# A change to a kernel

A Trainium2 kernel in raw Bass. Each change is traced through the code before it is run; then its result is given, and at the end why.

## The inputs

The reference program's inputs, by name, type and shape:

~~~text
x: float32 [8, 256, 32, 32]
L0_conv_ln_g: float32 [12, 256]
L0_conv_ln_b: float32 [12, 256]
L0_conv_proj_w: float32 [12, 256, 256]
L0_conv_proj_b: float32 [12, 256]
L0_conv_convf_w: float32 [12, 256, 256]
L0_conv_convf_b: float32 [12, 256]
L0_conv_convb_w: float32 [12, 256, 256]
L0_conv_convb_b: float32 [12, 256]
L0_conv_dbc_w: float32 [12, 64, 256]
L0_conv_dtp_w: float32 [12, 256, 32]
L0_conv_dtp_b: float32 [12, 256]
L0_conv_A_log: float32 [12, 256, 16]
L0_conv_D_param: float32 [12, 256]
~~~

## The kernel

This version passes the check below. Parts that the changes do not touch are left out, as marked.

~~~python
from contextlib import ExitStack
import concourse.bass as bass
from concourse import mybir
from concourse.alu_op_type import AluOpType as ALU
ACT = mybir.ActivationFunctionType
F32 = mybir.dt.float32
BF16 = mybir.dt.bfloat16
P = 128
HALF = 512
EPS = 1e-5
TABLES = "natural_log_exp_and_others"
def conv_seq_kernel(nc, x, ln_g, ln_b, proj_w, proj_b, convf_w, convf_b, convb_w, convb_b,
                    dbc_w, dtp_w, dtp_b, A_log, D_param, out):
    LAYERS, D = ln_g.shape
    NB, _, HH, WW = x.shape
    T = HH * WW
    DT = D // P
    NH = T // HALF
    RANK = dtp_w.shape[2]
    NS = A_log.shape[2]
    BC = 2 * NS
# ... lines 22 to 27 stand in the diff
    SEED = 8
    LAG0, LAG_LEAST, LAG_MOST = 5, 2, 5
    FIRST = 6
    PARTS = 6
# ... lines 32 to 38 stand in the diff
    G_, B_, PB_, CFB_, CBB_, DTB_, DP_ = range(N_VEC)
    RAW_DMAS = 4 + 1 + 1 + N_VEC
    x_d = x.rearrange("b (c p) h w -> b p c (h w)", p=P)
    out_d = out.rearrange("b (c p) h w -> b p c (h w)", p=P)
    with ExitStack() as ctx:
        def sb(name, shape, dt=F32):
# ... lines 45 to 52 stand in the diff
        delta0 = sb("delta0", [P, DT, T])
        u0 = sb("u0", [P, DT, T])
        parts0 = sb("parts0", [P, T], BF16)
        delta1 = [sb(f"delta1_{s}", [P, DT, T]) for s in range(2)]
        u1 = [sb(f"u1_{s}", [P, DT, T]) for s in range(2)]
        parts1 = [sb(f"parts1_{s}", [P, T], BF16) for s in range(2)]
        a_step = [sb(f"a_step{s}", [P, DT, NS]) for s in range(2)]
        tmp = sb("tmp", [P, DT, T])
        xp = sb("xp", [P, DT, T])
        pre = sb("pre", [P, DT, T])
        xf = sb("xf", [P, DT, T])
        dbc = sb("dbc", [P, T])
        def delta_of(d, s):
            return delta1[s] if d else delta0
        def u_of(d, s):
            return u1[s] if d else u0
        def parts_of(d, s):
            return parts1[s] if d else parts0
        def xs_of(d, s):
            return w[s] if d else xf
        dA = [sb(f"dA{i}", [P, T]) for i in range(NDA)]
        ring = [sb(f"ring{i}", [P, T]) for i in range(NR)]
        c_sb = [sb(f"c{i}", [P, T]) for i in range(NC)]
        raw_w = sb("raw_w", [P, DT, D])
        raw_dbc = sb("raw_dbc", [P, D])
        raw_dtp = sb("raw_dtp", [P, DT, P])
        raw_vec = sb("raw_vec", [P, N_VEC, DT])
        raw_a = sb("raw_a", [P, DT, NS])
        wt = [sb(f"wt{i}", [P, DT, D]) for i in range(3)]
        wt_dbc = sb("wt_dbc", [P, 2 * DT, P])
        vec = sb("vec", [P, N_VEC, DT])
# ... lines 84 to 90 stand in the diff
        c_rows = nc.dram_tensor("c_rows", (2, DIRS, NS, T), F32, kind="Internal").ap()
        consts_clear = sem("consts_clear")
        consts_ready = sem("consts_ready")
        raw_loaded = sem("raw_loaded")
        square_loaded = sem("square_loaded")
        vec_copied = sem("vec_copied")
        turned = sem("turned")
        turned_out = sem("turned_out")
        bias_sum = sem("bias_sum")
        bias_ready = sem("bias_ready")
        a_exp = sem("a_exp")
        a_neg = sem("a_neg")
# ... lines 103 to 114 left out
        conv_ready = sem("conv_ready")
        conv_out = sem("conv_out")
        abs_done = sem("abs_done")
        exp_done = sem("exp_done")
        ln_done = sem("ln_done")
# ... lines 120 to 122 left out
        xs_ready = sem("xs_ready")
        dbc_ready = sem("dbc_ready")
        dbc_out = sem("dbc_out")
        dtp_ready = sem("dtp_ready")
        dtp_out = sem("dtp_out")
        hi_ready = sem("hi_ready")
        rest_ready = sem("rest_ready")
        mid_ready = sem("mid_ready")
        parts_ready = sem("parts_ready")
        delta_ready = sem("delta_ready")
        u_ready = sem("u_ready")
        diag_ready = sem("diag_ready")
        skip_summed = sem("skip_summed")
        w_loaded = sem("w_loaded")
        a_ready = sem("a_ready")
        gated = sem("gated")
        out_ready = sem("out_ready")
        da_ready = sem("da_ready")
        v_ready = sem("v_ready")
        h_ready = sem("h_ready")
        p_ready = sem("p_ready")
        summed = sem("summed")
        b_ready = sem("b_ready")
        c_stored = sem("c_stored")
        c_loaded = [sem(f"c_loaded{i}") for i in range(NC)]
        def tiles(it, k):
            return it * TILES + (SEED + k)
        CHAINS = 5
        conv_chain = [1, 3]
        delta_chain = [2, 4]
        layers_steps = [(e, h) for h in range(NH) for e in range(DT)]
        def half(h):
            return slice(h * HALF, (h + 1) * HALF)
        def early(it, n):
            return isinstance(it, int) and it < n
        block = ctx.enter_context(nc.Block())
        def run_layers(weights, slots, prepare, begin, tail, load_raw, e, first=FIRST):
            def no_weights(part):
                pass
            def turn(it, s, more, next_weights=no_weights):
                slots(it, s, first, TILES, more > 0, no_weights)
                if more:
                    slots(it + 1, 1 - s, 0, first, more > 1, next_weights)
                else:
                    tail(it, s)
            load_raw(0)
            for part in range(PARTS):
                weights(part, 0, 0)
            for k in range(TILES):
                prepare(k, 0, 0)
            begin()
            slots(0, 0, 0, first, True, no_weights)
            with e.Fori(0, LAYERS - 1) as layer:
                load_raw(layer + 1)
                with e.Fori(0, NB // 2 - 1) as pair:
                    it = layer * NB + pair * 2
                    turn(it, 0, 2)
                    turn(it + 1, 1, 2)
                it = layer * NB + (NB - 2)
                turn(it, 0, 2, lambda part: weights(part, layer + 1, it + 2))
                turn(it + 1, 1, 2)
            last = (LAYERS - 1) * NB
            with e.Fori(0, NB // 2 - 1) as pair:
                it = pair * 2 + last
                turn(it, 0, 2)
                turn(it + 1, 1, 2)
            turn(last + NB - 2, 0, 1)
            turn(last + NB - 1, 1, 0)
        def nothing(*_):
# ... lines 192 to 201 stand in the diff
            def load_w(it, src, s, b):
                sp.wait_ge(skip_summed, it * (DIRS * DT) + DIRS * DT)
                sp.dma_start(w[s][:], src[b]).then_inc(w_loaded, 16)
            def store(it, s, b):
                sp.wait_ge(out_ready, it + 1)
# ... lines 207 to 221 stand in the diff
                step(b, b, x_d, x_d if b < NB - 1 else out_d)
            with sp.Fori(1, LAYERS - 1) as layer:
                for b in range(NB):
                    step(layer * NB + b, b, out_d, out_d)
            last = (LAYERS - 1) * NB
            for b in range(NB):
                step(last + b, b, out_d, out_d, b < NB - 1)
            store(last + NB - 1, 1, NB - 1)
            sp.wait_ge(stored, 16 * (last + NB))
        @block.gpsimd
        def _(pool):
            nc.gpsimd.memset(ident[:], 0.0).then_inc(consts_clear, 1)
            nc.gpsimd.memset(select[:], 0.0).then_inc(consts_clear, 1)
            nc.gpsimd.memset(raw_dtp[:], 0.0).then_inc(consts_ready, 1)
            nc.gpsimd.memset(mean_w[:], 1.0 / D).then_inc(consts_ready, 1)
            nc.gpsimd.memset(eps[:], EPS).then_inc(consts_ready, 1)
            pool.wait_ge(consts_clear, 2)
            nc.gpsimd.affine_select(out=ident[:], in_=ident[:], compare_op=ALU.not_equal, fill=1.0,
                                    base=0, pattern=[[-1, P]], channel_multiplier=1).then_inc(consts_ready, 1)
            for part in range(3):
                pool.wait_ge(consts_clear, 2 + part)
                nc.gpsimd.affine_select(out=select[:], in_=select[:], compare_op=ALU.not_equal, fill=1.0,
                                        base=-BC * part, pattern=[[-1, NS], [0, P]],
                                        channel_multiplier=1).then_inc(consts_clear, 1)
            pool.wait_ge(consts_clear, 5)
# ... lines 247 to 286 stand in the diff
                for k in range(k0, k1):
                    product(it, k, s)
                    if k == FIRST - 1 and not early(it, 1):
                        finish(it - 1, 1 - s)
                    if more:
                        prepare(k, it + 1, 1 - s)
            run_layers(nothing, slots, prepare, nothing, finish, nothing, pool)
        @block.scalar
        def _(act):
            nc.scalar.preload_act_table_set(TABLES)
            act.sem_inc(da_ready, SEED)
            act.wait_ge(consts_ready, 5)
# ... lines 299 to 301 left out
            def load_raw(layer):
# ... lines 303 to 314 left out
                for i, vd in enumerate((ln_g, ln_b, proj_b, convf_b, convb_b, dtp_b, D_param)):
                    act.dma_start(raw_vec[:, i, :], vd[one].rearrange("o (c p) -> p (o c)", p=P),
                                  allow_slow_non_contiguous=True).then_inc(raw_loaded, 16)
            def weights(part, layer, n):
                one = slice(layer, layer + 1) if isinstance(layer, int) else bass.ds(layer, 1)
                def copy_turned(j):
                    act.wait_ge(turned, layer * 4 + (j + 1))
                    if j in (0, 2):
                        load_square(j // 2 + 1, one)
                    dst = (wt[0], wt_dbc, wt[1], wt[2])[j]
                    nc.scalar.copy(dst[:].rearrange("p c d -> p (c d)"), bank[j % 2][:]).then_inc(turned_out, 1)
                if part == 0:
                    act.wait_ge(raw_loaded, (layer + 1) * (16 * RAW_DMAS))
                    act.wait_ge(a_ready, n)
                    nc.scalar.activation(a_cur[:], raw_a[:], ACT.Exp).then_inc(a_exp, 1)
                for j in range(4):
                    if part == ACT_TURNED[j]:
                        copy_turned(j)
                if part == PARTS - 1:
# ... lines 334 to 344 stand in the diff
            def abs_exp(chain, n, src):
                nc.scalar.activation(tmp[:], src[:], ACT.Abs).then_inc(abs_done, 1)
                act.wait_ge(abs_done, n * CHAINS + (chain + 1))
                nc.scalar.activation(tmp[:], tmp[:], ACT.Exp, scale=-1.0).then_inc(exp_done, 1)
            def log1p(chain, n):
# ... lines 350 to 427 stand in the diff
                act.wait_ge(delta_ready, n * 2)
                th = tmp[:, 0, half(h)]
                nc.scalar.activation(th, bank[h][:], ACT.Ln, bias=eps[:, 0:1]).then_inc(logvar, 1)
                act.wait_ge(logvar, n * 2 + (h + 1))
                nc.scalar.activation(th, th, ACT.Exp, scale=-0.5).then_inc(rstd_ready, 1)
            def slots(it, s, k0, k1, more, weights):
                for k in range(k0, k1):
                    tile_exp(it, k, s)
                    weights(k - AHEAD)
                    if more:
                        prepare(k - AHEAD, it + 1, 1 - s)
            run_layers(weights, slots, prepare, nothing, nothing, load_raw, act, FIRST + AHEAD)
        @block.tensor
        def _(pe):
            pe.sem_inc(summed, SEED)
            pe.wait_ge(consts_ready, 5)
            def weights(part, layer, n):
                for j in range(4):
                    if part != PE_TURNS[j]:
                        continue
                    if j == 0:
                        pe.wait_ge(raw_loaded, (layer + 1) * (16 * RAW_DMAS))
                        pe.wait_ge(dtp_out, n * (2 * FILLS))
                    if j > 1:
                        pe.wait_ge(turned_out, layer * 4 + (j - 1))
                    if j != 1:
                        pe.wait_ge(square_loaded, layer * 48 + (0, 0, 1, 2)[j] * 16 + 16)
                    for q in range(4):
                        if j != 1:
                            src = raw_w[:, q % DT, (q // DT) * P:(q // DT + 1) * P]
                        else:
                            src = raw_dbc[:, q * P:(q + 1) * P] if q < DT else raw_dtp[:, q - DT, :]
                        mm = pe.transpose(bank[j % 2][:, q * P:(q + 1) * P], src, ident[:])
                    mm.then_inc(turned, 1)
                if part == PE_BIAS:
                    pe.wait_ge(turned_out, layer * 4 + 3)
                    pe.wait_ge(vec_copied, layer + 1)
                    for e in range(DT):
                        for c in range(DT):
                            mm = pe.matmul(bank[0][:, e:e + 1], wt[0][:, c, e * P:(e + 1) * P],
                                           vec[:, B_, c:c + 1], start=(c == 0), stop=(c == DT - 1))
                    mm.then_inc(bias_sum, 1)
                if part == PARTS - 1:
# ... lines 471 to 498 stand in the diff
                for c in range(DT):
                    mm = pe.matmul(dst[:], lhs(c), rhs[:, c, half(h)], start=(c == 0), stop=(c == DT - 1))
# ... lines 501 to 556 stand in the diff
                for t in range(k - lag[k - 1], k - lag[k] + 1):
                    if t >= 0:
                        add_up(it, t)
                    elif not early(it, 1):
# ... lines 561 to 582 stand in the diff
            dve.sem_inc(h_ready, SEED)
            def weights(part, layer, n):
                if part == 0:
                    dve.wait_ge(raw_loaded, (layer + 1) * (16 * RAW_DMAS))
                    dve.wait_ge(delta_ready, n * 2)
                    dve.wait_ge(diag_ready, n * DT)
                    nc.vector.tensor_copy(vec[:], raw_vec[:]).then_inc(vec_copied, 1)
                    dve.wait_ge(a_exp, layer + 1)
                    nc.vector.tensor_scalar(a_cur[:], a_cur[:], -1.0, None, ALU.mult).then_inc(a_neg, 1)
                if part == PARTS - 1:
                    dve.wait_ge(bias_sum, layer + 1)
                    dve.wait_ge(vec_copied, layer + 1)
                    nc.vector.tensor_tensor(pbias[:], bank[0][:, 0:DT], vec[:, PB_, :], ALU.add).then_inc(bias_ready, 1)
                    for c in range(DT):
# ... lines 597 to 666 stand in the diff
def kernel(**inputs):
    import numpy as _np
    import concourse.bacc as _bacc
    from concourse import mybir as _mybir
    from concourse.bass_utils import run_bass_kernel_spmd as _run
    nc = _bacc.Bacc("TRN2", target_bir_lowering=False, num_devices=1)
    arrays, args = {}, []
    for name in _INS:
        a = _np.ascontiguousarray(inputs[name])
        arrays[f"in_{name}_dram"] = a
        args.append(nc.dram_tensor(f"in_{name}_dram", a.shape, _mybir.dt.from_np(a.dtype), kind="ExternalInput").ap())
    for i, (shape, dtype) in enumerate(_OUTS):
        dt = _mybir.dt.from_np(_np.dtype(dtype))
        args.append(nc.dram_tensor(f"out_{i}_dram", shape, dt, kind="ExternalOutput").ap())
# ... lines 681 to 684 left out
~~~

## The check

Each version is built for the chip and then run in the instruction-level simulator with its race detector on. The run must end, and the outputs must be finite and agree with the reference within bounds. A version can fail by a data race, a semaphore race, a deadlock, NaN or inf, wrong values, a read of memory that it has not written, or a refusal by the build. The simulator fills memory that was never written with NaN and refuses most reads of bytes that still belong to an earlier tile.

## Change 1, to the kernel above

~~~diff
--- before.py
+++ after.py
@@ -22,6 +22,7 @@
     DIRS = 2
     GROUPS = DIRS * NS
     TILES = GROUPS * DT
+    HALF_TILES = TILES // DT
     FILLS = DT * NH
     assert DT == 2 and NH == 2 and BC == 32 and RANK == 32 and NB % 2 == 0
     NDA, NR, NC = 4, 8, 4
@@ -32,7 +33,17 @@
     PE_TURNS = (0, 1, 3, 4)
     ACT_TURNED = (0, 1, 3, 5)
     PE_BIAS = 4
-    CONV_AT = ((19, 20, 22, 24), (43, 44, 45, 46))
+    DIR_OF = (1, 0)
+    MEAN_AT, CENTRE_AT, SQUARE_AT = (5, 7), (8, 10), (10, 12)
+    VAR_AT, RSTD_AT, NORM_AT, PROJ_AT = (11, 13), (12, 14), (13, 15), 14
+    GATE_ABS, GATE_LN, GATE_MIN, GATE_EXP, GATE_MUL = 19, 20, 22, 23, 24
+    CONV_AT = ((19, 20, 22, 24), (41, 42, 43, 44))
+    XS_EXP, XS_LN, XS_AT = (26, 45), (27, 46), (30, 48)
+    DBC_AT, DTP_AT = (31, 49), (33, 51)
+    REST_AT, MID_AT, PARTS_AT = (35, 53), (37, 55), (38, 56)
+    DELTA_EXP, DELTA_LN, DELTA_AT, U_AT = (39, 55), (40, 56), (41, 58), (41, 59)
+    DIAG_AT, A_STEP_AT = 39, 57
+    SKIPS = ((8, 9), (39, 40))
     FINISH = 2
     AHEAD = 3
     N_VEC = 7
@@ -45,8 +56,8 @@
             return ctx.enter_context(nc.sbuf_tensor(name, shape, dt))
         def sem(name):
             return ctx.enter_context(nc.semaphore(name))
-        y = ctx.enter_context(nc.psum_tensor("y", [P, DT, T], F32))
-        b_rep = ctx.enter_context(nc.psum_tensor("b_rep", [P, T], F32))
+        y = ctx.enter_context(nc.psum_tensor("y", [P, T], F32))
+        bv = [ctx.enter_context(nc.psum_tensor(f"bv{i}", [P, T], F32)) for i in range(2)]
         bank = [ctx.enter_context(nc.psum_tensor(f"bank{i}", [P, HALF], F32)) for i in range(2)]
         w = [sb(f"w{s}", [P, DT, T]) for s in range(2)]
         z = [sb(f"z{s}", [P, DT, T]) for s in range(2)]
@@ -84,7 +95,7 @@
         pbias = sb("pbias", [P, DT])
         a_cur = sb("a_cur", [P, DT, NS])
         ident = sb("ident", [P, P])
-        diag_d = sb("diag_d", [P, DT, P])
+        diag_d = [sb(f"diag_d{s}", [P, DT, P]) for s in range(2)]
         mean_w = sb("mean_w", [P, P])
         select = sb("select", [P, NS, P], BF16)
         eps = sb("eps", [P, 1])
@@ -192,10 +203,11 @@
             pass
         @block.sync
         def _(sp):
-            def load_c(it, g, s):
-                sp.wait_ge(p_ready, tiles(it, DT * (g + 1 - NC)))
-                sp.dma_start(c_sb[g % NC][:], c_rows[s, g // NS, g % NS:g % NS + 1, :].to_broadcast([P, T])
-                             ).then_inc(c_loaded[g % NC], 16)
+            def load_c(it, k, s):
+                sp.wait_ge(p_ready, tiles(it, k + 1 - NC))
+                d, n = (k // NS) % DIRS, k % NS
+                sp.dma_start(c_sb[k % NC][:], c_rows[s, d, n:n + 1, :].to_broadcast([P, T])
+                             ).then_inc(c_loaded[k % NC], 16)
             def load_x(n, src, b):
                 sp.wait_ge(delta_ready, n * 2)
                 sp.dma_start(pre[:], src[b]).then_inc(x_loaded, 16)
@@ -207,15 +219,14 @@
                 sp.dma_start(out_d[b], z[s][:]).then_inc(stored, 16)
             def step(it, b, src, next_src, more=True):
                 s = b % 2
-                for g in range(GROUPS):
-                    if early(it, 1) and g % NS == 0:
-                        sp.wait_ge(c_stored, 16 * (g // NS + 1))
-                    load_c(it, g, s)
-                    if g == 3 and more:
+                sp.wait_ge(c_stored, it * 32 + 32)
+                for k in range(TILES):
+                    load_c(it, k, s)
+                    if k == 3 and more:
                         load_x(it + 1, next_src, (b + 1) % NB)
-                    if g == 7 and not early(it, 1):
+                    if k == 11 and not early(it, 1):
                         store(it - 1, 1 - s, (b - 1) % NB)
-                    if g == 24:
+                    if k == 50:
                         load_w(it, src, s, b)
             load_x(0, x_d, 0)
             for b in range(NB):
@@ -247,40 +258,37 @@
             pool.sem_inc(consts_ready, 1)
             pool.sem_inc(p_ready, SEED)
             def product(it, k, s):
-                g = k // DT
                 pool.wait_ge(h_ready, tiles(it, k + 1))
-                pool.wait_ge(c_loaded[g % NC], it * (16 * GROUPS // NC) + (16 * (g // NC) + 16))
-                nc.gpsimd.tensor_tensor(ring[k % NR][:], ring[k % NR][:], c_sb[g % NC][:],
+                pool.wait_ge(c_loaded[k % NC], it * (16 * TILES // NC) + (16 * (k // NC) + 16))
+                nc.gpsimd.tensor_tensor(ring[k % NR][:], ring[k % NR][:], c_sb[k % NC][:],
                                         ALU.mult).then_inc(p_ready, 1)
             def prepare(k, n, s):
                 for h in range(NH):
-                    if k == 13 + 2 * h:
+                    if k == NORM_AT[h]:
                         pool.wait_ge(rstd_ready, n * 2 + (h + 1))
                         pool.wait_ge(centred, n * 2 + (h + 1))
                         wh = w[s][:, :, half(h)]
                         nc.gpsimd.tensor_tensor(wh, wh, tmp[:, 0:1, half(h)].to_broadcast([P, DT, HALF]),
                                                 ALU.mult).then_inc(normed, 1)
-                if k == 24:
+                if k == GATE_MUL:
                     pool.wait_ge(gate_sig, n + 1)
                     if not early(n, 2):
                         pool.wait_ge(stored, (n - 1) * 16)
                     nc.gpsimd.tensor_tensor(z[s][:], xp[:], tmp[:], ALU.mult).then_inc(gate_ready, 1)
-                for d in range(DIRS):
+                for j, d in enumerate(DIR_OF):
                     ps = parts_of(d, s)
-                    if k == (45, 63)[d]:
-                        pool.wait_ge(c_stored, n * 32 + (16 * d + 16))
-                    if k == (35, 55)[d]:
-                        pool.wait_ge(hi_ready, n * 2 + (d + 1))
-                        pool.wait_ge(xs_ready, n * 2 + (d + 1))
+                    if k == REST_AT[j]:
+                        pool.wait_ge(hi_ready, n * 2 + (j + 1))
+                        pool.wait_ge(xs_ready, n * 2 + (j + 1))
                         nc.gpsimd.tensor_tensor(tmp[:, 0, :], dbc[:], ps[:], ALU.subtract).then_inc(rest_ready, 1)
-                    if k == (43, 63)[d]:
-                        pool.wait_ge(delta_ready, n * 2 + (d + 1))
+                    if k == U_AT[j]:
+                        pool.wait_ge(delta_ready, n * 2 + (j + 1))
                         if d == 0 and not early(n, 1):
-                            pool.wait_ge(v_ready, tiles(n - 1, TILES // 2))
+                            pool.wait_ge(v_ready, tiles(n - 1, TILES - NS))
                         nc.gpsimd.tensor_tensor(u_of(d, s)[:], delta_of(d, s)[:], xs_of(d, s)[:],
                                                 ALU.mult).then_inc(u_ready, 1)
             def finish(it, s):
-                pool.wait_ge(gated, it + 1)
+                pool.wait_ge(gated, it * DT + DT)
                 pool.wait_ge(w_loaded, it * 16 + 16)
                 nc.gpsimd.tensor_tensor(z[s][:], z[s][:], w[s][:], ALU.add).then_inc(out_ready, 1)
             def slots(it, s, k0, k1, more, weights):
@@ -334,11 +342,10 @@
                     act.wait_ge(vec_copied, layer + 1)
                     act.wait_ge(bias_ready, layer + 1)
             def tile_exp(it, k, s):
-                d, n, c = k // (NS * DT), (k // DT) % NS, k % DT
+                c, d, n = k // HALF_TILES, (k // NS) % DIRS, k % NS
                 if k == 0:
                     act.wait_ge(a_ready, it + 1)
-                if k % (TILES // 2) == 0:
-                    act.wait_ge(delta_ready, it * 2 + (d + 1))
+                    act.wait_ge(delta_ready, it * 2 + 2)
                 act.wait_ge(h_ready, tiles(it, k + 1 - NDA))
                 nc.scalar.activation(dA[k % NDA][:], delta_of(d, s)[:, c, :], ACT.Exp,
                                      scale=a_step[s][:, c, n:n + 1]).then_inc(da_ready, 1)
@@ -350,78 +357,81 @@
                 act.wait_ge(exp_done, n * CHAINS + (chain + 1))
                 nc.scalar.activation(tmp[:], tmp[:], ACT.Ln, bias=1.0).then_inc(ln_done, 1)
             def prepare(k, n, s):
-                if k in (12, 14):
-                    rstd(n, (k - 12) // 2)
                 for h in range(NH):
-                    if k == 10 + 2 * h:
+                    if k == RSTD_AT[h]:
+                        rstd(n, h)
+                    if k == SQUARE_AT[h]:
                         act.wait_ge(centred, n * 2 + (h + 1))
                         nc.scalar.activation(pre[:, :, half(h)], w[s][:, :, half(h)], ACT.Square).then_inc(squared, 1)
                 for i, (e, h) in enumerate(layers_steps):
-                    if k == 15 + i:
+                    if k == PROJ_AT + 1 + i:
                         act.wait_ge(proj_ready, n * FILLS + (i + 1))
                         nc.scalar.activation(xp[:, e, half(h)], bank[i % 2][:], ACT.Identity,
                                              bias=pbias[:, e:e + 1]).then_inc(xp_ready, 1)
-                if k == 19:
+                if k == GATE_ABS:
                     act.wait_ge(xp_ready, n * FILLS + FILLS)
                     act.wait_ge(normed, n * 2 + 2)
                     abs_exp(0, n, xp)
-                if k == 20:
+                if k == GATE_LN:
                     log1p(0, n)
-                if k == 23:
+                if k == GATE_EXP:
                     act.wait_ge(gate_log, n + 1)
                     nc.scalar.activation(tmp[:], tmp[:], ACT.Exp).then_inc(gate_sig, 1)
-                for d in range(DIRS):
+                for j, d in enumerate(DIR_OF):
                     for i, (e, h) in enumerate(layers_steps):
-                        if k == CONV_AT[d][i] + 1:
-                            act.wait_ge(conv_ready, n * (2 * FILLS) + (d * FILLS + i + 1))
-                            if d == 0:
+                        if k == CONV_AT[j][i] + 1:
+                            act.wait_ge(conv_ready, n * (2 * FILLS) + (j * FILLS + i + 1))
+                            if j == 0:
                                 act.wait_ge(var_ready, n * 2 + 2)
                             else:
                                 act.wait_ge(delta_ready, n * 2 + 1)
                             nc.scalar.activation(pre[:, e, half(h)], bank[i % 2][:], ACT.Identity,
                                                  bias=vec[:, CFB_ + d, e:e + 1]).then_inc(conv_out, 1)
-                    if k == (26, 47)[d]:
-                        act.wait_ge(conv_out, n * (2 * FILLS) + (d + 1) * FILLS)
-                        if d == 0:
+                    if k == XS_EXP[j]:
+                        act.wait_ge(conv_out, n * (2 * FILLS) + (j + 1) * FILLS)
+                        if j == 0:
                             act.wait_ge(gate_ready, n + 1)
                         else:
                             act.wait_ge(delta_ready, n * 2 + 1)
-                        abs_exp(conv_chain[d], n, pre)
-                    if k == (27, 48)[d]:
-                        log1p(conv_chain[d], n)
+                        abs_exp(conv_chain[j], n, pre)
+                    if k == XS_LN[j]:
+                        log1p(conv_chain[j], n)
                     for h in range(NH):
-                        if k == (32, 52)[d] + h:
-                            act.wait_ge(dbc_ready, n * 4 + (2 * d + h + 1))
-                            act.wait_ge(parts_ready, n * 2 + d)
-                            act.wait_ge(c_stored, n * 32 + 16 * d)
+                        if k == DBC_AT[j] + 1 + h:
+                            act.wait_ge(dbc_ready, n * 4 + (2 * j + h + 1))
+                            act.wait_ge(parts_ready, n * 2 + j)
+                            act.wait_ge(c_stored, n * 32 + 16 * j)
                             nc.scalar.copy(dbc[:, half(h)], bank[h][:]).then_inc(dbc_out, 1)
                     for i, (e, h) in enumerate(layers_steps):
-                        if k == (34, 54)[d] + i:
-                            act.wait_ge(dtp_ready, n * (2 * FILLS) + (d * FILLS + i + 1))
-                            act.wait_ge(xs_ready, n * 2 + (d + 1))
+                        if k == DTP_AT[j] + 1 + i:
+                            act.wait_ge(dtp_ready, n * (2 * FILLS) + (j * FILLS + i + 1))
+                            act.wait_ge(xs_ready, n * 2 + (j + 1))
                             nc.scalar.activation(pre[:, e, half(h)], bank[i % 2][:], ACT.Identity,
                                                  bias=vec[:, DTB_, e:e + 1]).then_inc(dtp_out, 1)
                     ps = parts_of(d, s)
-                    if k == (34, 54)[d]:
-                        act.wait_ge(dbc_out, n * 4 + (2 * d + 2))
+                    if k == DTP_AT[j] + 1:
+                        act.wait_ge(dbc_out, n * 4 + (2 * j + 2))
+                        if d == 0 and not early(n, 1):
+                            act.wait_ge(b_ready, (n - 1) * TILES + (TILES - NS))
                         nc.scalar.copy(ps[:], dbc[:]).then_inc(hi_ready, 1)
                         if not early(n, 1):
                             act.wait_ge(p_ready, tiles(n - 1, 0))
                         act.dma_start(c_rows[s, d], dbc[NS:2 * NS, :]).then_inc(c_stored, 16)
-                    if k == (37, 57)[d]:
-                        act.wait_ge(rest_ready, n * 2 + (d + 1))
+                    if k == MID_AT[j]:
+                        act.wait_ge(rest_ready, n * 2 + (j + 1))
                         for rows in (slice(BC, 2 * BC), slice(2 * BC, 3 * BC)):
                             nc.scalar.copy(ps[rows, :], tmp[rows, 0, :]).then_inc(mid_ready, 1)
-                    if k == (39, 59)[d]:
-                        act.wait_ge(dtp_out, n * (2 * FILLS) + (d + 1) * FILLS)
-                        act.wait_ge(parts_ready, n * 2 + (d + 1))
-                        abs_exp(delta_chain[d], n, pre)
-                    if k == (40, 60)[d]:
-                        log1p(delta_chain[d], n)
-                if k == 41:
-                    act.wait_ge(skip_summed, n * (DIRS * DT))
+                    if k == DELTA_EXP[j]:
+                        act.wait_ge(dtp_out, n * (2 * FILLS) + (j + 1) * FILLS)
+                        act.wait_ge(parts_ready, n * 2 + (j + 1))
+                        abs_exp(delta_chain[j], n, pre)
+                    if k == DELTA_LN[j]:
+                        log1p(delta_chain[j], n)
+                if k == DIAG_AT:
+                    if not early(n, 2):
+                        act.wait_ge(skip_summed, (n - 1) * (DIRS * DT))
                     for c in range(DT):
-                        nc.scalar.activation(diag_d[:, c, :], ident[:], ACT.Copy,
+                        nc.scalar.activation(diag_d[s][:, c, :], ident[:], ACT.Copy,
                                              scale=vec[:, DP_, c:c + 1]).then_inc(diag_ready, 1)
             def rstd(n, h):
                 act.wait_ge(var_ready, n * 2 + (h + 1))
@@ -471,28 +481,31 @@
                     pe.wait_ge(turned_out, layer * 4 + 4)
                     pe.wait_ge(scaled, (layer + 1) * DT)
                     pe.wait_ge(bias_ready, layer + 1)
-            def rep_b(it, g, s):
-                d, n = g // NS, g % NS
-                pe.wait_ge(parts_ready, it * 2 + (d + 1))
-                pe.wait_ge(v_ready, tiles(it, DT * g))
+            def rep_b(it, k, s):
+                d, n = (k // NS) % DIRS, k % NS
+                if k == 0:
+                    pe.wait_ge(parts_ready, it * 2 + 2)
+                pe.wait_ge(h_ready, tiles(it, k - 1))
                 for h in range(NH):
-                    mm = pe.matmul(b_rep[:, half(h)], select[:, n, :], parts_of(d, s)[:, half(h)],
+                    mm = pe.matmul(bv[k % 2][:, half(h)], select[:, n, :], parts_of(d, s)[:, half(h)],
                                    start=True, stop=True)
                 mm.then_inc(b_ready, 1)
             def add_up(it, k):
-                c = k % DT
+                c = k // HALF_TILES
                 pe.wait_ge(p_ready, tiles(it, k + 1))
-                if k == 0:
-                    pe.wait_ge(gated, it)
+                if k % HALF_TILES == 0:
+                    pe.wait_ge(gated, it * DT + c)
                 for h in range(NH):
-                    mm = pe.matmul(y[:, c, half(h)], ident[:], ring[k % NR][:, half(h)],
-                                   start=(k < DT), stop=(k >= TILES - DT), skip_group_check=True)
+                    mm = pe.matmul(y[:, half(h)], ident[:], ring[k % NR][:, half(h)],
+                                   start=(k % HALF_TILES == 0), stop=(k % HALF_TILES == HALF_TILES - 1),
+                                   skip_group_check=True)
                 mm.then_inc(summed, 1)
             def add_skip(it, s, d, c):
-                pe.wait_ge(diag_ready, it * DT + DT)
-                pe.wait_ge(xs_ready, it * 2 + (d + 1))
+                if c == 0:
+                    pe.wait_ge(diag_ready, it * DT + DT)
+                    pe.wait_ge(xs_ready, it * 2 + 2)
                 for h in range(NH):
-                    mm = pe.matmul(y[:, c, half(h)], diag_d[:, c, :], xs_of(d, s)[:, c, half(h)],
+                    mm = pe.matmul(y[:, half(h)], diag_d[s][:, c, :], xs_of(d, s)[:, c, half(h)],
                                    start=False, stop=False, skip_group_check=True)
                 mm.then_inc(skip_summed, 1)
             def over_channels(dst, lhs, rhs, h):
@@ -501,56 +514,59 @@
                 return mm
             def prepare(k, n, s):
                 for h in range(NH):
-                    if k == (5, 7)[h]:
+                    if k == MEAN_AT[h]:
                         pe.wait_ge(x_loaded, (n + 1) * 16)
                         pe.wait_ge(dtp_out, n * (2 * FILLS))
                         over_channels(bank[h], lambda c: mean_w[:], pre, h).then_inc(mean_ready, 1)
-                    if k == (11, 13)[h]:
+                    if k == VAR_AT[h]:
                         pe.wait_ge(squared, n * 2 + (h + 1))
                         pe.wait_ge(centred, n * 2 + (h + 1))
                         over_channels(bank[h], lambda c: mean_w[:], pre, h).then_inc(var_ready, 1)
                 for i, (e, h) in enumerate(layers_steps):
                     cols = slice(e * P, (e + 1) * P)
-                    if k == 14 + i:
+                    if k == PROJ_AT + i:
                         pe.wait_ge(normed, n * 2 + (h + 1))
                         if i < 2:
                             pe.wait_ge(logvar, n * 2 + (i + 1))
                         else:
                             pe.wait_ge(xp_ready, n * FILLS + (i - 1))
                         over_channels(bank[i % 2], lambda c: wt[0][:, c, cols], w[s], h).then_inc(proj_ready, 1)
-                    for d in range(DIRS):
-                        if k == CONV_AT[d][i]:
+                    for j, d in enumerate(DIR_OF):
+                        if k == CONV_AT[j][i]:
                             if i < 2:
-                                if d == 0:
+                                if j == 0:
                                     pe.wait_ge(xp_ready, n * FILLS + (i + 3))
                                 else:
                                     pe.wait_ge(dtp_out, n * (2 * FILLS) + (i + 3))
                             else:
                                 pe.wait_ge(xp_ready, n * FILLS + FILLS)
-                                pe.wait_ge(conv_out, n * (2 * FILLS) + (d * FILLS + i - 1))
+                                pe.wait_ge(conv_out, n * (2 * FILLS) + (j * FILLS + i - 1))
                             over_channels(bank[i % 2], lambda c: wt[1 + d][:, c, cols], xp, h).then_inc(conv_ready, 1)
-                        if k == (33, 53)[d] + i:
-                            pe.wait_ge(dbc_out, n * 4 + (2 * d + 1 + (i if i < 2 else h)))
+                        if k == DTP_AT[j] + i:
+                            pe.wait_ge(dbc_out, n * 4 + (2 * j + 1 + (i if i < 2 else h)))
                             if i >= 2:
-                                pe.wait_ge(dtp_out, n * (2 * FILLS) + (d * FILLS + i - 1))
+                                pe.wait_ge(dtp_out, n * (2 * FILLS) + (j * FILLS + i - 1))
                             pe.matmul(bank[i % 2][:], wt_dbc[:, DT + e, :], dbc[:, half(h)],
                                       start=True, stop=True).then_inc(dtp_ready, 1)
-                for d in range(DIRS):
+                for j, d in enumerate(DIR_OF):
                     for h in range(NH):
-                        if k == (31, 51)[d] + h:
-                            pe.wait_ge(xs_ready, n * 2 + (d + 1))
-                            pe.wait_ge(conv_out, n * (2 * FILLS) + (d * FILLS + 3 + h))
+                        if k == DBC_AT[j] + h:
+                            pe.wait_ge(xs_ready, n * 2 + (j + 1))
+                            pe.wait_ge(conv_out, n * (2 * FILLS) + (j * FILLS + 3 + h))
                             over_channels(bank[h], lambda c: wt_dbc[:, c, :], xs_of(d, s), h).then_inc(dbc_ready, 1)
-            SKIPS = (8, 9, 24, 38)
-            fills = {5, 7, 11, 13, *range(14, 18), *CONV_AT[0], *range(31, 37), *CONV_AT[1], *range(51, 57)}
+            fills = {*MEAN_AT, *VAR_AT, *range(PROJ_AT, PROJ_AT + 4)}
+            for j in range(DIRS):
+                fills |= {*CONV_AT[j], *range(DBC_AT[j], DBC_AT[j] + 2), *range(DTP_AT[j], DTP_AT[j] + 4)}
             lag, now, run = [], LAG0, 0
             for k in range(TILES):
                 run = run + 1 if (k in fills) == (k - 1 in fills) else 1
+                held = k % HALF_TILES <= LAG0
+                ending = k % HALF_TILES >= HALF_TILES - 5
                 if k in fills and run % 2 == 1:
                     now = min(now + 1, LAG_MOST)
-                elif k > LAG0 and k not in fills and run % 2 == 0:
-                    now = max(now - 1, LAG_LEAST if k < 57 else LAG0)
-                if k >= 60:
+                elif not held and k not in fills and run % 2 == 0:
+                    now = max(now - 1, LAG_LEAST if not ending else LAG0)
+                if held or k % HALF_TILES >= HALF_TILES - 2:
                     now = LAG0
                 lag.append(now)
             def add_due(it, k):
@@ -561,22 +577,24 @@
                         add_up(it - 1, t + TILES)
             def slots(it, s, k0, k1, more, weights):
                 for k in range(k0, k1):
-                    if k % DT == 0:
-                        if k + DT < TILES:
-                            rep_b(it, k // DT + 1, s)
-                        elif more:
-                            rep_b(it + 1, 0, 1 - s)
+                    if k + 2 < TILES:
+                        rep_b(it, k + 2, s)
+                    elif more:
+                        rep_b(it + 1, k + 2 - TILES, 1 - s)
                     add_due(it, k)
-                    if k in SKIPS:
-                        i = SKIPS.index(k)
-                        add_skip(it, s, i // DT, i % DT)
+                    for c in range(DT):
+                        if k in SKIPS[c]:
+                            add_skip(it, s, SKIPS[c].index(k), c)
                     weights(k)
                     if more:
                         prepare(k, it + 1, 1 - s)
+            def begin():
+                rep_b(0, 0, 0)
+                rep_b(0, 1, 0)
             def tail(it, s):
                 for k in range(TILES - LAG0, TILES):
                     add_up(it, k)
-            run_layers(weights, slots, prepare, lambda: rep_b(0, 0, 0), tail, nothing, pe)
+            run_layers(weights, slots, prepare, begin, tail, nothing, pe)
         @block.vector
         def _(dve):
             dve.sem_inc(v_ready, SEED)
@@ -597,70 +615,75 @@
                         nc.vector.tensor_scalar(wt[0][:, c, :], wt[0][:, c, :], vec[:, G_, c:c + 1], None,
                                                 ALU.mult).then_inc(scaled, 1)
             def times_b(it, k, s):
-                d, c = k // (NS * DT), k % DT
-                if k % (TILES // 2) == 0:
-                    dve.wait_ge(u_ready, it * 2 + (d + 1))
-                dve.wait_ge(b_ready, it * GROUPS + (k // DT + 1))
-                dve.wait_ge(summed, tiles(it, k + 1 - NR))
-                nc.vector.tensor_tensor(ring[k % NR][:], u_of(d, s)[:, c, :], b_rep[:], ALU.mult).then_inc(v_ready, 1)
+                c, d = k // HALF_TILES, (k // NS) % DIRS
+                if k == 0:
+                    dve.wait_ge(u_ready, it * 2 + 2)
+                dve.wait_ge(b_ready, it * TILES + (k + 1))
+                nc.vector.tensor_tensor(bv[k % 2][:], u_of(d, s)[:, c, :], bv[k % 2][:],
+                                        ALU.mult).then_inc(v_ready, 1)
             def scan(it, k):
-                d = k // (NS * DT)
+                d = (k // NS) % DIRS
                 dve.wait_ge(v_ready, tiles(it, k + 1))
                 dve.wait_ge(da_ready, tiles(it, k + 1))
-                a, b = dA[k % NDA][:], ring[k % NR][:]
+                dve.wait_ge(summed, tiles(it, k + 1 - NR))
+                h, a, b = ring[k % NR][:], dA[k % NDA][:], bv[k % 2][:]
                 if d:
-                    a, b = a[:, ::-1], b[:, ::-1]
-                nc.vector.tensor_tensor_scan(b, a, b, 0.0, ALU.mult, ALU.add).then_inc(h_ready, 1)
-            def finish(it, s):
-                dve.wait_ge(summed, tiles(it, TILES))
-                nc.vector.tensor_tensor(z[s][:], y[:], z[s][:], ALU.mult).then_inc(gated, 1)
+                    h, a, b = h[:, ::-1], a[:, ::-1], b[:, ::-1]
+                nc.vector.tensor_tensor_scan(h, a, b, 0.0, ALU.mult, ALU.add).then_inc(h_ready, 1)
+            def finish(it, s, c):
+                dve.wait_ge(summed, tiles(it, HALF_TILES * (c + 1)))
+                nc.vector.tensor_tensor(z[s][:, c, :], y[:], z[s][:, c, :], ALU.mult).then_inc(gated, 1)
             def prepare(k, n, s):
                 for h in range(NH):
-                    if k == (8, 10)[h]:
+                    if k == CENTRE_AT[h]:
                         dve.wait_ge(mean_ready, n * 2 + (h + 1))
                         if not early(n, 2):
                             dve.wait_ge(out_ready, n - 1)
                         nc.vector.tensor_tensor(w[s][:, :, half(h)], pre[:, :, half(h)],
                                                 bank[h][:].unsqueeze(1).to_broadcast([P, DT, HALF]),
                                                 ALU.subtract).then_inc(centred, 1)
-                if k == 22:
+                if k == GATE_MIN:
                     dve.wait_ge(ln_done, n * CHAINS + 1)
                     nc.vector.scalar_tensor_tensor(tmp[:], xp[:], 0.0, tmp[:], ALU.min,
                                                    ALU.subtract).then_inc(gate_log, 1)
-                for d in range(DIRS):
-                    if k == (30, 50)[d]:
-                        dve.wait_ge(ln_done, n * CHAINS + (conv_chain[d] + 1))
-                        dve.wait_ge(u_ready, n * 2 + d)
+                for j, d in enumerate(DIR_OF):
+                    if k == XS_AT[j]:
+                        dve.wait_ge(ln_done, n * CHAINS + (conv_chain[j] + 1))
+                        dve.wait_ge(u_ready, n * 2 + j)
                         if d == 0 and not early(n, 1):
-                            dve.wait_ge(skip_summed, n * (DIRS * DT) - DT)
+                            dve.wait_ge(skip_summed, n * (DIRS * DT))
                         nc.vector.scalar_tensor_tensor(xs_of(d, s)[:], pre[:], 0.0, tmp[:], ALU.max,
                                                        ALU.add).then_inc(xs_ready, 1)
-                    if k == (42, 62)[d]:
-                        dve.wait_ge(ln_done, n * CHAINS + (delta_chain[d] + 1))
+                    if k == DELTA_AT[j]:
+                        dve.wait_ge(ln_done, n * CHAINS + (delta_chain[j] + 1))
                         nc.vector.scalar_tensor_tensor(delta_of(d, s)[:], pre[:], 0.0, tmp[:], ALU.max,
                                                        ALU.add).then_inc(delta_ready, 1)
-                for d in range(DIRS):
-                    if k == (38, 58)[d]:
-                        dve.wait_ge(mid_ready, n * 4 + (2 * d + 2))
+                for j, d in enumerate(DIR_OF):
+                    if k == PARTS_AT[j]:
+                        dve.wait_ge(mid_ready, n * 4 + (2 * j + 2))
                         ps, rows = parts_of(d, s), slice(2 * BC, 3 * BC)
                         nc.vector.tensor_tensor(ps[rows, :], tmp[rows, 0, :], ps[rows, :],
                                                 ALU.subtract).then_inc(parts_ready, 1)
-                if k == 56:
+                if k == A_STEP_AT:
                     nc.vector.tensor_copy(a_step[s][:], a_cur[:]).then_inc(a_ready, 1)
             def slots(it, s, k0, k1, more, weights):
-                for g in range(k0 // DT, k1 // DT):
-                    for c in range(DT):
-                        times_b(it, g * DT + c, s)
-                    for c in range(DT):
-                        scan(it, g * DT + c)
-                    if g == FINISH and not early(it, 1):
-                        finish(it - 1, 1 - s)
-                    for c in range(DT):
-                        weights(g * DT + c)
+                for k in range(k0, k1, 2):
+                    times_b(it, k, s)
+                    times_b(it, k + 1, s)
+                    scan(it, k)
+                    scan(it, k + 1)
+                    if k == 2 * FINISH and not early(it, 1):
+                        finish(it - 1, 1 - s, 1)
+                    if k == HALF_TILES + 2 * FINISH:
+                        finish(it, s, 0)
+                    for i in range(2):
+                        weights(k + i)
                     if more:
-                        for c in range(DT):
-                            prepare(g * DT + c, it + 1, 1 - s)
-            run_layers(weights, slots, prepare, nothing, finish, nothing, dve)
+                        for i in range(2):
+                            prepare(k + i, it + 1, 1 - s)
+            def tail(it, s):
+                finish(it, s, 1)
+            run_layers(weights, slots, prepare, nothing, tail, nothing, dve)
 _INS = ['x'] + ['L0_conv_' + n for n in ('ln_g', 'ln_b', 'proj_w', 'proj_b', 'convf_w', 'convf_b', 'convb_w',
                                          'convb_b', 'dbc_w', 'dtp_w', 'dtp_b', 'A_log', 'D_param')]
 _OUTS = [((8, 256, 32, 32), 'float32')]
~~~

### Trace

1. The diff, hunk by hunk.
 - Constants: adds HALF_TILES and the slot tables. CONV_AT changes, and direction 1 is now prepared first (`DIR_OF = (1, 0)`).
 - PSUM: `y` shrinks to [P, T]; `bv[0..1]` replace `b_rep`; in SBUF `diag_d` is doubled.
 - sync: C rows are loaded per tile into `c_sb[k % NC]`, and the c_stored wait moves to the head of `step`.
 - gpsimd: `product` and `prepare` are reindexed. The u0 wait becomes `TILES - NS`, and `gated` counts two per item.
 - scalar: tile order becomes channel, direction, state; a b_ready wait is added before parts0; the diag copy waits on skip_summed.
 - tensor: `rep_b` runs per tile, `add_up` makes one group per channel, `SKIPS` moves, and the `lag` schedule has new `held` and `ending` terms.
 - vector: `times_b` works in place in `bv`; `scan` writes `ring`; `finish` runs once per channel.

2. Sizes. BC == 32 gives NS = 16, so GROUPS = 32, TILES = 64 and HALF_TILES = 32. T = 1024 with NH = 2. PSUM per partition: y 4 KiB, bv 8 KiB, bank 4 KiB, 16 KiB in all, exactly eight banks. SBUF growth is one [P, 2, 128] fp32 tensor, 1 KiB per partition.

3. Operands. `times_b` reads u from SBUF and bv from PSUM and writes fp32 into bv. `scan` has dA in SBUF and bv in PSUM, with output in SBUF. Each has a single PSUM tensor input, which the Trainium skill's PSUM page allows for VectorE. Gpsimd still touches only ring and c_sb.

4. Is bv reused too early? `rep_b(it, k)` waits `h_ready` at tiles(it, k - 1), so scans through k - 2 are complete. For k = 2 that is scan 0, the last reader of bv[0]. For the next item's k = 0 it is scan 62 of the current item. `times_b` waits b_ready at it*64 + k + 1, and `scan` waits v_ready at k + 1. bv is ordered.

5. Are the single buffers of direction 0 safe? Its last tile is k = 47 of 48..63 following. parts0 waits b_ready for 48 tiles, and u0 waits v_ready for 48. delta0 is written at prepare slot 58, after DVE's scan 58 waited on da_ready past tile 47. xf waits skip_summed n*4, which covers every skip of item n - 1. These close.

6. C ring: `load_c(it, k)` waits p_ready at tiles(it, k - 3), meaning products through k - 4, the last reader of c_sb[k % 4]. The product waits it*256 + 16*(k//4) + 16, one 16 per load on each of four semaphores. This matches.

7. The y handover. Tile 32 has start=True and waits gated at it*2 + 1. DVE does `finish(it, s, 0)` at pair 36, waiting summed at tiles(it, 32). Tile 31 is added at PE slot 36 when the lag is 5; rep_b(38) before it needs only scan 36, which precedes this finish on DVE. No cycle. Skips at 8, 9 and 39, 40 fall after the starts at slots 5 and 37.

8. Does the new lag list add each tile once? `add_due` uses `range(k - lag[k - 1], k - lag[k] + 1)`. A rise by one gives an empty range and a fall by one gives two tiles. A rise by two would be empty and leave the next slot starting one tile too early, so the list must never rise by two.

9. The fills are 5, 7, 11, 13, 14-17, 19, 20, 22, 24, 31-36, 41-44, 49-54. First part: slots 0-8 hold lag 5. Slot 9 is a non-fill with run 2, giving 4; slot 11 returns it to 5. Slot 26 has run 2, giving 4. Slot 28 has run 4 and `ending` true (28 >= 27), giving max(3, 5) = 5. That rise is one, so the first half is sound. Slots 30-37 are 5.

10. Second part. Slot 38 gives 4, slot 40 gives 3, fill 41 gives 4, fill 43 (run 3) gives 5. Slot 46 gives 4, 48 gives 3, fill 49 gives 4, fill 51 gives 5, held at 5 through 54. Slot 55 has run 1: 5. Slot 56, run 2: 4. Slot 57: 4. Slot 58, run 4: 58 % 32 = 26, so `ending` is false and the lag becomes 3. Slot 59: 3. Slot 60, run 6, 28 >= 27: max(2, 5) = 5. The list rises from 3 to 5.

11. Effect. Slot 59 adds range(56, 57): tile 56. Slot 60 adds range(57, 56): nothing. Slot 61 adds range(56, 57): tile 56 again. Slot 62 adds 57, slot 63 adds 58, and slots 0-4 of the next item add 59-63. Tile 56 is accumulated twice in y for channel 1, since `start` is false there. Each item therefore issues 65 add_up calls, and `summed` advances by 65, not 64.

12. What does the extra increment open? For item 0, `finish(0, s, 1)` waits summed at tiles(0, 64) = 72. With seed 8 and the duplicate, 72 is reached after tile 62, at PE slot 3 of item 1. Tile 63 is added at slot 4, behind rep_b(1, 6). DVE at that point has waited b_ready only through tile 5 of item 1, issued at PE slot 3 before tile 62's add. Thus nothing orders DVE's read of y against PE's write of y for tile 63. PE does not wait on gated until slot 5.

13. Does the ring suffer too? `scan(it + 1, k)` follows rep_b(k) at PE slot k - 2, which comes after the adds of slot k - 3, tile k - 8 with lag 5. The Trainium skill's TensorE page states matmuls start and complete in program order, so b_ready orders the ring reads. The ring stays covered at this boundary; y does not. All waits are `>=` and the counter only runs ahead, so no deadlock follows. The surplus grows by one per item, so later y finishes pass earlier still.

14. Weighing. The duplicated tile is fixed by plain Python arithmetic and makes finite wrong values on every schedule. The same surplus increment leaves the DVE read of y unordered with the last TensorE accumulation, in the same PSUM banks. That pair occurs at the first item boundary, before outputs are compared, so the race detector should report it first. The remaining alternative is a report of wrong values, if that detector passes over the pair.

Verdict before the run: it fails with a data race (chance of passing: 4 in 100).

### Result

The version failed with a data race.

~~~text
PsumBankConflict: PSUM bank conflict (core 0): PE WRITE(y) and the earlier DVE READ(y) both use PSUM bank 0, partitions 0-31, and nothing orders them: the earlier instruction is DVE instruction #167 and engine PE is only synchronized with DVE instructions through #165.
Prior Instruction I-16643 : DVE TensorTensor wait:S[summed]>=R[DVE_tmp_16573] out=[dt.float32@z0_set+1024:[[2048, 128], [1, 1024]]] in=[dt.float32@y_set:[[1024, 128], [1, 1024]], dt.float32@z0_set+1024:[[2048, 128], [1, 1024]]] op=AluOpType.mult  update:S[gated]++1
Current Instruction I-11589 :  PE Matmult wait:S[p_ready]>=R[PE_tmp_11586] out=[dt.float32@y_set:[[1024, 128], [1, 512]]] in=[dt.float32@ring7_set:[[1024, 128], [1, 512]], dt.float32@ident_set:[[128, 128], [1, 128]]] start_tensor_calc=False stop_tensor_calc=True tile_size=(128, 128) tile_position=(0, 0) 
~~~

## Trying a fix

Steps 10 to 12 of the trace found this fault. The lag list rises from 3 to 5 at slot 60, so tile 56 is added twice. The surplus `summed` lets DVE #167, a `finish` on `y`, pass before PE adds `ring7`, tile 63; PE knows DVE only through #165.

~~~diff
--- before.py
+++ after.py
@@ -562,5 +562,5 @@
                 run = run + 1 if (k in fills) == (k - 1 in fills) else 1
                 held = k % HALF_TILES <= LAG0
-                ending = k % HALF_TILES >= HALF_TILES - 5
+                ending = k % HALF_TILES >= HALF_TILES - 6
                 if k in fills and run % 2 == 1:
                     now = min(now + 1, LAG_MOST)
~~~

Slot 58 is now `ending`, so the lag goes 4 to 5 there, and slot 26 stays at 5. Every rise is at most one, and each item gets 64 adds. `finish` then waits for tile 63, and tile 0 waits on `gated`. Memory is unchanged. Holding lag 5 from slot 58 still meets the eight-slot ring. A second fault in later items, so far hidden by the early stop, is the main risk, since several waits changed. Chance of passing: 82 in 100.

The patched version passed the check.

The run bears out that the rise by two was the fault, and the check found no second one behind it; the patched version was not run on a chip. The patch cures it, placing tile 56 once. It gives up the lag of 4 at slots 26 and 27 and of 3 at slots 58 and 59, so tiles there are added later. The expression is still unguarded: other slot tables could bring back such a rise, and an assert on the list would catch it.

## Why change 1 failed

Two rules decide the case. The list must name each tile once per item, which comes from the code of `add_due`. The read of `y` must be ordered against the last accumulation, which comes from the message.

In the passing kernel the same range was safe: fills ran to slot 56, the lag was back at 5 by slot 55, and `LAG_LEAST if k < 57 else LAG0` held it. The result on trn2 would be wrong as well: the double sum is certain from the code (not run), and the Trainium skill's PSUM page warns of wrong data on collisions.

The trace in hindsight. The forecast before the first run was right. Step 10 decided it, and steps 11 and 12 carried it to the unordered write; these three hold. The last sentence of step 3 is false as written: it holds for `product`, but gpsimd's `prepare` and `finish` also touch `w`, `z`, `tmp`, `xp`, `dbc` and others, all in SBUF, so the PSUM point stands. The result settles step 14's doubt: the detector stops at this pair before any comparison of outputs. The ring claim of step 13 for the doubled schedule was not run beyond the reported pair, and the doubled value of tile 56 was not compared with the reference. The patched version does not have the doubled tile. No deciding step rested on left-out lines.

To carry over. When a change retunes slot tables that feed a computed lag schedule, list the lag for every slot and check that the ranges name each tile exactly once, since one repeated tile also makes a counting semaphore run ahead of its waits.
